# A change to a kernel

A Trainium2 kernel in raw Bass. Each change is traced through the code before it is run; then its result is given, and at the end why.

## The inputs

The reference program's inputs, by name, type and shape:

~~~text
x: float32 [3125, 64]
src: int32 [53125]
dst: int32 [53125]
edge_attr_16: float32 [53125, 16]
L0_gnn_W1: float32 [64, 64]
L0_gnn_b1: float32 [64]
L0_gnn_W2: float32 [64, 64]
L0_gnn_b2: float32 [64]
L0_gnn_gamma: float32 [64]
L0_gnn_beta: float32 [64]
L1_gnn_W1: float32 [64, 256]
L1_gnn_b1: float32 [256]
L1_gnn_W2: float32 [256, 256]
L1_gnn_b2: float32 [256]
L1_gnn_W3: float32 [256, 64]
L1_gnn_b3: float32 [64]
L2_gnn_enc_W: float32 [64, 64]
L2_gnn_enc_b: float32 [64]
L2_gnn_msg_W1: float32 [3, 144, 64]
L2_gnn_msg_b1: float32 [3, 64]
L2_gnn_msg_W2: float32 [3, 64, 64]
L2_gnn_msg_b2: float32 [3, 64]
L2_gnn_gru_Wih: float32 [3, 64, 192]
L2_gnn_gru_Whh: float32 [3, 64, 192]
L2_gnn_gru_bih: float32 [3, 192]
L2_gnn_gru_bhh: float32 [3, 192]
L2_gnn_ro_W1: float32 [64, 64]
L2_gnn_ro_b1: float32 [64]
L2_gnn_ro_W2: float32 [64, 64]
L2_gnn_ro_b2: float32 [64]
L3_gnn_W1: float32 [64, 64]
L3_gnn_a_src1: float32 [64]
L3_gnn_a_dst1: float32 [64]
L3_gnn_b1: float32 [64]
L3_gnn_W2: float32 [64, 64]
L3_gnn_a_src2: float32 [64]
L3_gnn_a_dst2: float32 [64]
L3_gnn_b2: float32 [64]
~~~

## The kernel

This version passes the check below. Parts that the changes do not touch are left out, as marked.

~~~python
from contextlib import ExitStack
import concourse.bass as bass
from concourse import mybir
F32 = mybir.dt.float32
I32 = mybir.dt.int32
I16 = mybir.dt.int16
BF16 = mybir.dt.bfloat16
ALU = mybir.AluOpType
ACT = mybir.ActivationFunctionType
AX = mybir.AxisListType
P = 128
N, E, D = 3125, 53125, 64
NT = -(-N // P)
NP = NT * P
COLS, GROUPS = 8, 4
SPAN = COLS * GROUPS
L = -(-E // P)
L = -(-L // SPAN) * SPAN
EP = P * L
NG = L // COLS
TRIPS = L // SPAN
# ... lines 22 to 27 stand in the diff
NC = -(-NP // CH)
BN_EPS = LN_EPS = 1e-5
SLOPE = 0.2
BIG = 1e30
NLAYER = 3
# ... lines 33 to 35 left out
NORM = [("std", "A"), ("norm", "V")]
PHASES = {
# ... lines 38 to 55 stand in the diff
    names = [name for name, _ in PHASES[phase]]
    return [(names[k], step - k) for step in range(NC + len(names) - 1) for k in reversed(range(len(names)))
# ... lines 58 to 68 left out
    def __init__(self, k, hot, width=D, fed=(0, 0, 0, 0), lent=(0, 0, 0, 0)):
        self.k, self.hot, self.width, self.u, self.fed, self.lent = k, hot, width, sum(hot), fed, lent
# ... lines 71 to 105 left out
EBANK = 6
# ... lines 107 to 111 left out
def slot_of(k, g):
    return (k * NG + g) % RING
def stores_before(k, g):
    return (k * NG + g) // RING
def tiles(c):
    return range(c * CH // P, min(NT, (c + 1) * CH // P))
def cols(c):
    return slice(c * CH, min(NP, (c + 1) * CH))
class Chain:
    def __init__(self, eng, sem):
        self.eng, self.sem, self.n = eng, sem, 0
    def link(self, ins):
        ins.then_inc(self.sem, 1)
        self.n += 1
        self.eng.wait_ge(self.sem, self.n)
# ... lines 127 to 130 left out
def build(nc, a, out):
    with ExitStack() as ctx:
        ctx.enter_context(nc.allow_non_contiguous_dma(reason="a few columns of one value per partition"))
        def sb(name, shape, dt=F32):
            return ctx.enter_context(nc.sbuf_tensor(name, shape, dt))
        def sem(name):
            return ctx.enter_context(nc.semaphore(name))
        def dram(name, shape, dt=F32):
# ... lines 139 to 152 left out
        FM = [big[:, PLACE[k] * NP:(PLACE[k] + 1) * NP] for k in range(8)]
        spans = sb("spans", [P, NP])
# ... lines 155 to 160 left out
        xN = sb("xN", [P, NT, D])
        nodes = sb("nodes", [P, NT * (W + WG)])
        yN = nodes[:, 0:NT * W].rearrange("p (t d) -> p t d", t=NT)
        gN = nodes[:, NT * W:].rearrange("p (t d) -> p t d", t=NT)
        ringG = sb("ringG", [P, RING, COLS * WG])
# ... lines 166 to 176 left out
        ident = sb("ident", [P, P])
# ... lines 178 to 184 left out
        has = sb("has", [P, NT])
# ... lines 186 to 192 stand in the diff
        end_i = sb("end_i", [P, NT], I32)
# ... lines 194 to 199 left out
        below = sb("below", [P, 2])
# ... lines 201 to 208 stand in the diff
        tails = sb("tails", [P, W + 2])
# ... lines 210 to 212 left out
        last_row = sb("last_row", [1, P])
# ... lines 214 to 227 stand in the diff
        w_e_parts = sb("w_e_parts", [P, 3, NLAYER * D], BF16)
        w_e_mix = sb("w_e_mix", [P, NLAYER * D], BF16)
        node_minus = sb("node_minus", [P, NT])
        b_pq = sb("b_pq", [P, NLAYER, 2 * D])
        w_m2 = sb("w_m2", [W, NLAYER, D])
        w_rz = sb("w_rz", [P, NLAYER, P])
# ... lines 234 to 242 stand in the diff
        def hot_of(way):
# ... lines 244 to 269 left out
        ps = ctx.enter_context(nc.psum_tensor("ps", [P, 8, 512], F32))
# ... lines 271 to 280 left out
        vchain = sem("vchain")
# ... lines 282 to 297 left out
        sums_in = [sem(f"sums_in{c}") for c in range(NC)]
# ... lines 299 to 302 left out
        maxima_ready, maxima_turned = sem("maxima_ready"), sem("maxima_turned")
# ... lines 304 to 309 stand in the diff
            return (done_a if WHO[name] == "A" else done_v), DONE_AT[name, c]
        src_d, dst_d, x_d, ef_d = a["src"], a["dst"], a["x"], a["edge_attr_16"]
# ... lines 312 to 317 stand in the diff
            return x[:, tiles(c).start:tiles(c).stop, 0:width]
        def rows_of(k, g):
            return ringG[:, slot_of(k, g), 0:COLS * PASSES[k].width]
# ... lines 321 to 326 stand in the diff
# ... lines 327 to 332 left out
        weight_loads = [
            (w01[:], a["L0_gnn_W1"]), (w02[:], a["L0_gnn_W2"]),
            (c0[:, 0:1], a["L0_gnn_b1"].unsqueeze(1)), (c0[:, 1:2], a["L0_gnn_b2"].unsqueeze(1)),
            (c0[:, 2:3], a["L0_gnn_gamma"].unsqueeze(1)), (c0[:, 3:4], a["L0_gnn_beta"].unsqueeze(1)),
            (w11[:], a["L1_gnn_W1"]), (w12[:], a["L1_gnn_W2"].rearrange("(k p) n -> p k n", p=P)),
# ... lines 338 to 344 stand in the diff
            (w_m2[0:D], a["L2_gnn_msg_W2"].rearrange("l k n -> k l n")),
# ... lines 346 to 349 left out
# ... lines 350 to 357 stand in the diff
            weight_loads.append((w_e[n * EF:(n + 1) * EF].rearrange("k (l n) -> k l n", l=NLAYER),
                                 a["L2_gnn_msg_W1"][:, 2 * D:, :].rearrange("l k n -> k l n")))
# ... lines 360 to 368 stand in the diff
        block = ctx.enter_context(nc.Block())
        @block.sync
        def _(sp):
# ... lines 372 to 492 left out
            for l in range(NLAYER):
# ... lines 494 to 496 left out
                for c in range(NC):
# ... lines 498 to 503 stand in the diff
# ... lines 504 to 508 left out
            for l in range(2):
                next_sources(5 + l)
                for c in range(NC):
                    sp.wait_ge(*done(f"gh{l}", c))
                    sp.dma_start(chunk_of(tab[5 + l], c), chunk(gN, c, WG)).then_inc(table_out, 16)
                    sp.dma_start(chunk_of(adtab[l], c), chunk(adN, c, 2)).then_inc(adtab_out, 16)
# ... lines 515 to 518 left out
                for i in range(TRIPS):
# ... lines 520 to 526 stand in the diff
                                 yN[:, t.start:t.stop, 0:D]).then_inc(out_done, 16)
            sp.dma_start(out[full * P:N], yN[0:N - full * P, full, 0:D]).then_inc(out_done, 16)
            sp.wait_ge(out_done, 16 * (-(-full * P // CH) + 1))
# ... lines 530 to 598 left out
        def _(act):
# ... lines 600 to 671 left out
            def drain(out_ap, in_ap, fn, bias=0.0):
                return nc.scalar.activation(out_ap, in_ap, fn, bias=bias)
            def run_wave(phase, work):
                for name, c in wave(phase):
                    if WHO[name] == "A":
                        if is_filled(name):
                            act.wait_ge(*FILL(name, c))
                        work[name](c, cols(c)).then_inc(done_a, 1)
            def bank(c, lo=0, hi=D):
                n = cols(c)
# ... lines 682 to 693 stand in the diff
                nc.scalar.copy(hot_stage_h[n][:], hot_stage[n][:]).then_inc(hot_src_made, 1)
# ... lines 695 to 701 left out
            act.dma_start(sums_w[EP:EP + 1, :], zeros[0:1, 0:WG]).then_inc(zeros_out, 16)
            act_pass(0)
# ... lines 704 to 715 stand in the diff
                                                           scale=bn[:, 5:6]),
                "l0_std": std("l0_back")})
            act_pass(1)
            run_wave("gin1", {
                "l1_T": turn_to(FM[0]),
                "l1_w1a": lambda c, n: drain(FM[1][:, n], bank(c, 0, P), ACT.Relu, c1[:, 0:1]),
# ... lines 722 to 731 stand in the diff
                    drain(FM[4][D:P, n], bank(c), ACT.Sigmoid, b_z[0:D, l, 0:1])
                    return drain(FM[3][D:P, n], bank(c, D, P), ACT.Sigmoid, b_r[D:P, l, 0:1])
                def new_value(c, n, l=l):
                    act.wait_ge(*done(f"cell{l}", c))
                    return drain(FM[5][D:P, n], FM[5][D:P, n], ACT.Tanh, b_n[D:P, l, 0:1])
# ... lines 737 to 754 stand in the diff
            link = chain.link
            def wide(value, width=D):
                return value.unsqueeze(2).to_broadcast([P, value.shape[1], width])
            def leaky(out_ap, in_ap):
                return v.scalar_tensor_tensor(out_ap, in_ap, SLOPE, in_ap, ALU.mult, ALU.max)
            def banked(c, width=D):
                return ps[:, c, :].rearrange("p (t d) -> p t d", d=P)[:, 0:len(tiles(c)), 0:width]
            def run_wave(phase, work):
                for name, c in wave(phase):
                    if WHO[name] == "V":
                        work[name](c).then_inc(done_v, 1)
                        v.wait_ge(*done(name, c))
# ... lines 767 to 775 left out
            def start_piece(k, i, q):
# ... lines 777 to 781 left out
# ... lines 782 to 787 stand in the diff
                    v.wait_ge(bank_done, BANKS_BEFORE[k] + i * way.banks)
            def make_tile(k, i, q, x):
                way, m = PASSES[k], k * TRIPS + i
                if x < len(way.mine(q)):
                    t = way.mine(q)[x]
                    ins = v.tensor_scalar(hot_of(way)[t], src_hot[m % 2][:, 0:way.u * P], node_f[:, t:t + 1], None,
# ... lines 794 to 892 left out
            def attend_trip(l, i):
# ... lines 894 to 896 left out
                for j in range(GROUPS):
# ... lines 898 to 915 left out
                    for u in range(COLS):
# ... lines 917 to 921 left out
                        ins = v.scalar_tensor_tensor(rows[:, u, 1:WG], before, expo[:, g % 2, 0, u:u + 1],
# ... lines 923 to 926 left out
                        else:
# ... lines 928 to 943 stand in the diff
                    v.wait_ge(*done(prefix + "_std", c))
                    r = rstd[:, t.start:t.stop]
                    link(v.reciprocal(r, r))
                    return v.tensor_tensor(chunk(dst, c), chunk(yN, c), wide(r), ALU.mult)
                return go
            def back(name):
# ... lines 950 to 956 stand in the diff
                    v.wait_ge(sums_in[c], 16 * len(tiles(c)) * (k + 1))
                    v.wait_ge(*FILL(name, c))
                    link(v.tensor_tensor(chunk(yN, c), chunk(gN, c), banked(c), ALU.add))
                    return extra(c)
                return go
            def add_x(c):
                return v.tensor_tensor(chunk(yN, c), chunk(yN, c), chunk(xN, c), ALU.add)
            def message_table(l):
                def go(c):
                    v.wait_ge(*FILL(f"pq{l}", c))
                    return v.tensor_tensor(chunk(pq, c, P), banked(c, P), b_pq[:, l, :].unsqueeze(1).to_broadcast(
                        [P, len(tiles(c)), P]), ALU.add)
                return go
# ... lines 970 to 975 left out
# ... lines 976 to 981 stand in the diff
# ... lines 982 to 1027 left out
            v.tensor_scalar(last_row[:], pen_row[:, 1:P + 1], -1.0, None, ALU.is_lt).then_inc(lasts_ready, 1)
# ... lines 1029 to 1034 stand in the diff
            link(v.tensor_tensor(w_e[:], w_e[:], w_e_parts[:, 0], ALU.subtract))
            link(v.tensor_copy(w_e_parts[:, 1], w_e[:]))
            v.tensor_tensor(w_e_parts[:, 2], w_e[:], w_e_parts[:, 1], ALU.subtract).then_inc(w_e_split, 1)
# ... lines 1038 to 1050 left out
            link(v.tensor_scalar(FM[1], FM[1], tail[:, 0:1], None, ALU.is_le))
# ... lines 1052 to 1078 stand in the diff
            link(v.tensor_tensor(bn[:, 6:7], bn[:, 0:1], bn[:, 5:6], ALU.mult))
            v.tensor_tensor(bn[:, 7:8], c0[:, 3:4], bn[:, 6:7], ALU.subtract).then_inc(bn_scale_ready, 1)
# ... lines 1081 to 1084 left out
            for i in range(TRIPS):
                pooled_trip(1, i)
                if i < 8:
# ... lines 1088 to 1094 left out
                    v.tensor_tensor(ef_parts[:, 2], raw, ef_parts[:, 1], ALU.subtract).then_inc(ef_split, 1)
# ... lines 1096 to 1116 stand in the diff
                v.wait_ge(q_row_in, 16 * (l + 1))
                v.wait_ge(q_in[0], 16 * (l * (NG // QRING) + 1))
                for u in range(COLS):
                    link(running(2 + l, 0, u, ringQ[:, 0, :], q_row[:, l, :]))
# ... lines 1121 to 1129 stand in the diff
                    n = cols(c)
# ... lines 1131 to 1134 left out
                def state(c, l=l):
                    v.wait_ge(*done(f"tanh{l}", c))
                    n = cols(c)
                    h, x = STATE[:, n], FM[5][D:P, n]
# ... lines 1139 to 1150 stand in the diff
                v.wait_ge(ad_row_in, 16 * (l + 1))
                link(v.tensor_tensor_scan(ad_e[:, :, 0], same[:], ad_e[:, :, 0], ad_row[:, l, 0:1], ALU.mult, ALU.add))
                make_unit(k, 1)
# ... lines 1154 to 1161 stand in the diff
                v.tensor_tensor_scan(car_row[:, 1, ::-1], pen_row[:, 1:P + 1][:, ::-1], car_row[:, 0, ::-1], -BIG,
# ... lines 1163 to 1167 left out
                v.wait_ge(tail_scale, l + 1)
# ... lines 1169 to 1209 stand in the diff
            def run_wave(phase, work):
                names = [name for name, _ in PHASES[phase]]
                for name, c in wave(phase):
                    if is_filled(name):
                        k = names.index(name)
                        if k:
                            pe.wait_ge(*done(names[k - 1], c))
                        work[name](c).then_inc(filled, 1)
            def carries(tails, width=D):
                def go(c):
                    for j, t in enumerate(tiles(c)):
                        mm = pe.matmul(ps[:, c, j * P:j * P + width], spans[:, t * P:(t + 1) * P], tails,
                                       start=True, stop=True)
                    return mm
                return go
            def turn(source, width=D):
                def go(c):
                    for j, t in enumerate(tiles(c)):
# ... lines 1228 to 1239 stand in the diff
                    for q, (wt, x) in enumerate(pairs):
                        mm = pe.matmul(ps[0:rows, c, 0:n.stop - n.start], wt, x[:, n], start=(q == 0),
                                       stop=(q == len(pairs) - 1))
                    return mm
                return go
            def node_product(x, wt, width):
                def go(c):
                    for j, t in enumerate(tiles(c)):
                        mm = pe.matmul(ps[:, c, j * P:j * P + width], x[:, t * P:(t + 1) * P], wt, start=True,
                                       stop=True)
                    return mm
                return go
# ... lines 1252 to 1322 left out
            pe.transpose(ps[0:1, 7, 0:P], flag[:, 4:5], ident[:]).then_inc(pens_turned, 1)
            pe.wait_ge(lasts_ready, 1)
            pe.transpose(ps[:, 7, 0:1], last_row[:], ones[0:1, :]).then_inc(lasts_turned, 1)
# ... lines 1326 to 1335 stand in the diff
                fetch_unit(1, trip_of(i))
            pe.wait_ge(summed, 2 * NG)
            run_wave("gin1", {
                "l1_carry": carries(last_row_of(1)), "l1_T": turn(yN),
# ... lines 1340 to 1360 stand in the diff
            for l in range(2):
# ... lines 1362 to 1367 left out
                pe.transpose(ps[0:1, 7, 0:P], running_max[:, L:L + 1], ident[:]).then_inc(maxima_turned, 1)
# ... lines 1369 to 1376 stand in the diff
# ... lines 1377 to 1397 left out
~~~

## The check

Each version is built for the chip and then run in the instruction-level simulator with its race detector on. The run must end, and the outputs must be finite and agree with the reference within bounds. A version can fail by a data race, a semaphore race, a deadlock, NaN or inf, wrong values, a read of memory that it has not written, or a refusal by the build. The simulator fills memory that was never written with NaN and refuses most reads of bytes that still belong to an earlier tile. The race detector takes semaphore waits and drains, with what follows from them, as order. Queue order serves between TensorE's matmuls and transposes, except in the row-tile case below; on another engine it does not order a compute instruction's write after an earlier compute instruction's read, whatever the distance. It also counts as data races, when nothing orders them, two engines on one PSUM bank and 32-partition quadrant, reads included; two matmuls from different row tiles of one tiling mode into one bank and quadrant; and two Pool instructions in which different Q7 cores both read or both write the same 16 partitions, the cores being counted from each operand's start partition. A wait on an engine's compute instruction covers its earlier compute instructions. Most reads of SBUF or PSUM bytes last written under another tensor's name are refused, padding included.

## Change 1, to the kernel above

~~~diff
--- before.py
+++ after.py
@@ -22,6 +22,7 @@
 RING, QRING, ERING = 8, 4, 4
 W = D + 1
 WG = D + 2
+WX = D + 3
 HID = 256
 EF = 16
 CH = 512
@@ -38,18 +39,18 @@
     "gin0": [("l0_carry", "V"), ("l0_T", "A"), ("l0_w1", "A"), ("l0_w2", "A"), ("l0_stats", "V")],
     "gin0_end": [("l0_bn", "A"), ("l0_back", "V")] + [("l0_" + n, w) for n, w in NORM],
     "gin1": [("l1_carry", "V"), ("l1_T", "A"), ("l1_w1a", "A"), ("l1_w1b", "A"), ("l1_w2a", "A"), ("l1_w2b", "A"),
-             ("l1_w3", "A"), ("l1_back", "V")] + [("l1_" + n, w) for n, w in NORM]
-            + [("l2_T", "A"), ("enc", "A"), ("pq0", "V")],
+             ("l1_back", "V")] + [("l1_" + n, w) for n, w in NORM] + [("l2_T", "A"), ("pq0", "V")],
+    "enc": [("enc", "A")],
 }
 for _l in range(NLAYER):
-    PHASES[f"gru{_l}"] = [(f"carry{_l}", "V"), (f"T{_l}", "A"), (f"agg{_l}", "A"), (f"rz{_l}", "A"),
+    PHASES[f"gru{_l}"] = [(f"T{_l}", "A"), (f"agg{_l}", "A"), (f"rz{_l}", "A"),
                           (f"cell{_l}", "V"), (f"tanh{_l}", "A"), (f"state{_l}", "V")]
     PHASES[f"gru{_l}"] += ([(f"pq{_l + 1}", "V")] if _l < NLAYER - 1 else
-                           [("ro1", "A"), ("ro2", "A"), ("l2_back", "V")] + [("l2_" + n, w) for n, w in NORM]
-                           + [("gT0", "A"), ("gh0", "V")])
-PHASES["gat0"] = [("gmax0", "V"), ("gexp0", "A"), ("gmix0", "V"), ("gT1", "A"), ("gh1", "V")]
-PHASES["gat1"] = [("gmax1", "V"), ("gexp1", "A"), ("gmix1", "V")] + [("l3_" + n, w) for n, w in NORM]
-UNFILLED = ("std", "norm", "tanh", "state", "gmix", "gexp", "stats", "bn")
+                           [("ro1", "A"), ("l2_back", "V")] + [("l2_" + n, w) for n, w in NORM]
+                           + [("gT0", "A"), ("gh0", "A")])
+PHASES["gat0"] = [("gtop0", "V"), ("gexp0", "A"), ("gmix0", "V"), ("gT1", "A"), ("gh1", "A")]
+PHASES["gat1"] = [("gtop1", "V"), ("gexp1", "A"), ("gmix1", "V")]
+UNFILLED = ("std", "norm", "tanh", "state", "gtop", "gmix", "gexp", "stats", "bn")
 def is_filled(name):
     return not any(u in name for u in UNFILLED)
 def wave(phase):
@@ -186,7 +187,6 @@
         no_edge = sb("no_edge", [P, NT])
         deg = sb("deg", [P, NT])
         tmp = sb("tmp", [P, NT])
-        tmp2 = sb("tmp2", [P, NT])
         top = sb("top", [P, NT])
         gap3 = sb("gap3", [P, NT, 3])
         start_i = sb("start_i", [P, NT], I32)
@@ -201,8 +201,10 @@
         flag = sb("flag", [P, 6])
         stat = sb("stat", [P, NT])
         rstd = sb("rstd", [P, NT])
+        eps = sb("eps", [P, 1])
         adN = sb("adN", [P, NT, 2])
-        self_s = sb("self_s", [P, NT])
+        three = sb("three", [P, NT, 3])
+        top_beside = sb("top_beside", [P, NT])
         pair = sb("pair", [P, 2, 2, COLS])
         expo = sb("expo", [P, 2, 2, COLS])
         alpha = sb("alpha", [P, COLS])
@@ -214,14 +216,17 @@
         val_row = sb("val_row", [1, P])
         car_row = sb("car_row", [1, 2, P])
         bn = sb("bn", [D, 8])
-        bn_chunk = sb("bn_chunk", [D, 4, NC])
+        bn_chunk = sb("bn_chunk", [D, NC, 6])
         w01, w02 = sb("w01", [D, D]), sb("w02", [D, D])
         c0 = sb("c0", [D, 4])
         w11 = sb("w11", [D, HID])
         w12 = sb("w12", [P, 2, HID])
         w13 = sb("w13", [P, 2, D])
         c1 = sb("c1", [P, 4])
-        c13 = sb("c13", [D, 1])
+        b13 = sb("b13", [1, 4, D])
+        ones_row = sb("ones_row", [1, P])
+        centre = sb("centre", [D, D])
+        off_mean = sb("off_mean", [P, 4])
         enc_w, enc_b = sb("enc_w", [D, P]), sb("enc_b", [P, 1])
         w_pq = sb("w_pq", [P, NLAYER, 2 * D])
         w_e = sb("w_e", [P, NLAYER * D])
@@ -234,9 +239,12 @@
         w_n = sb("w_n", [P, NLAYER, P])
         b_z, b_r = sb("b_z", [P, NLAYER, 2]), sb("b_r", [P, NLAYER, 2])
         b_n = sb("b_n", [P, NLAYER, 2])
-        ro1, ro2, c_ro = sb("ro1", [P, D]), sb("ro2", [D, D]), sb("c_ro", [D, 2])
+        ro1, ro2, c_ro = sb("ro1", [P, W]), sb("ro2", [W, D]), sb("c_ro", [W, 1])
+        ew_pq = sb("ew_pq", [D, 2 * D])
         gw = sb("gw", [D, 2, D])
-        g_src, g_dst, g_b = sb("g_src", [P, 2, D]), sb("g_dst", [P, 2, D]), sb("g_b", [P, 2, D])
+        gwx = sb("gwx", [D, 2, WX])
+        g_a = sb("g_a", [D, 2, 3])
+        g_b0, g_b1 = sb("g_b0", [D, 1]), sb("g_b1", [P, D])
         def split_of(way):
             return FM[7].bitcast(BF16)[:, 0:NT * 3 * way.width].rearrange("p (t j) -> p t j", t=NT)
         beyond = big[:, 6 * NP:8 * NP]
@@ -304,6 +312,9 @@
         carries_ready, carries_turned = sem("carries_ready"), sem("carries_turned")
         tail_gap, tail_scale, tails_ready = sem("tail_gap"), sem("tail_scale"), sem("tails_ready")
         bn_scale_ready, bn_done = sem("bn_scale_ready"), sem("bn_done")
+        spread_ready, spread_done = sem("spread_ready"), sem("spread_done")
+        prep_filled, prep_drained = sem("prep_filled"), sem("prep_drained")
+        deg_ready, carried, node_weighted, normed = sem("deg_ready"), sem("carried"), sem("node_weighted"), sem("normed")
         out_done = sem("out_done")
         OPEN = 8
         def done(name, c):
@@ -312,6 +323,9 @@
         FILL = lambda name, c: (filled, FILLED_AT[name, c])
         STATE = FM[1][D:P]
         pq = FM[6].rearrange("p (t d) -> p t d", t=NT)
+        turned = FM[2][:, 0:3 * D]
+        enc_wide = FM[2][:, 3 * D:3 * D + P]
+        before_part = FM[7][:, 0:NT * W].rearrange("p (t d) -> p t d", d=W)
         def chunk_of(table, c):
             return table.rearrange("(t p) d -> p t d", p=P)[:, tiles(c).start:tiles(c).stop]
         def chunk(x, c, width=D):
@@ -321,6 +335,8 @@
         def last_row_of(k):
             w = PASSES[k].width
             return rows_of(k, NG - 1)[:, (COLS - 1) * w:]
+        def last_row_wide(k):
+            return ringG[:, slot_of(k, NG - 1), (COLS - 1) * D:COLS * D + 1]
         ef_raw_d = ef_d.rearrange("f (h x) -> (f h) x", h=8)
         def ef_mix_d(k):
             return ef_mix[k * EF:(k + 1) * EF].rearrange("f (h x) -> (f h) x", h=8)
@@ -338,7 +354,6 @@
             (w13[:], a["L1_gnn_W3"].rearrange("(k p) n -> p k n", p=P)),
             (c1[:, 0:1], a["L1_gnn_b1"][0:P].unsqueeze(1)), (c1[:, 1:2], a["L1_gnn_b1"][P:HID].unsqueeze(1)),
             (c1[:, 2:3], a["L1_gnn_b2"][0:P].unsqueeze(1)), (c1[:, 3:4], a["L1_gnn_b2"][P:HID].unsqueeze(1)),
-            (c13[:], a["L1_gnn_b3"].unsqueeze(1)),
             (enc_w[:, D:P], a["L2_gnn_enc_W"]), (enc_b[D:P], a["L2_gnn_enc_b"].unsqueeze(1)),
             (w_pq[D:P, :, 0:D], a["L2_gnn_msg_W1"][:, 0:D, :].rearrange("l k n -> k l n")),
             (w_pq[D:P, :, D:2 * D], a["L2_gnn_msg_W1"][:, D:2 * D, :].rearrange("l k n -> k l n")),
@@ -350,8 +365,9 @@
             (b_r[D:P, :, 0], bih[:, :, 0]), (b_r[D:P, :, 1], bhh[:, :, 0]),
             (b_z[0:D, :, 0], bih[:, :, 1]), (b_z[0:D, :, 1], bhh[:, :, 1]),
             (b_n[D:P, :, 0], bih[:, :, 2]), (b_n[D:P, :, 1], bhh[:, :, 2]),
-            (ro1[D:P], a["L2_gnn_ro_W1"]), (ro2[:], a["L2_gnn_ro_W2"]),
-            (c_ro[:, 0:1], a["L2_gnn_ro_b1"].unsqueeze(1)), (c_ro[:, 1:2], a["L2_gnn_ro_b2"].unsqueeze(1)),
+            (ro1[D:P, 0:D], a["L2_gnn_ro_W1"]), (ro2[0:D], a["L2_gnn_ro_W2"]),
+            (c_ro[0:D, 0:1], a["L2_gnn_ro_b1"].unsqueeze(1)), (ro2[D:W], a["L2_gnn_ro_b2"].unsqueeze(0)),
+            (g_b0[:], a["L3_gnn_b1"].unsqueeze(1)), (g_b1[:], a["L3_gnn_b2"].partition_broadcast(P)),
             (b_pq[:, :, D:2 * D], a["L2_gnn_msg_b1"].partition_broadcast(P)),
         ]
         for n in range(len(COMBOS)):
@@ -360,9 +376,11 @@
         for l in range(2):
             weight_loads += [
                 (gw[:, l, :], a[f"L3_gnn_W{l + 1}"]),
-                (g_src[:, l, :], a[f"L3_gnn_a_src{l + 1}"].partition_broadcast(P)),
-                (g_dst[:, l, :], a[f"L3_gnn_a_dst{l + 1}"].partition_broadcast(P)),
-                (g_b[:, l, :], a[f"L3_gnn_b{l + 1}"].partition_broadcast(P))]
+                (g_a[:, l, 0:1], a[f"L3_gnn_a_src{l + 1}"].unsqueeze(1)),
+                (g_a[:, l, 1:2], a[f"L3_gnn_a_dst{l + 1}"].unsqueeze(1)),
+                (g_a[:, l, 2:3], a[f"L3_gnn_a_src{l + 1}"].unsqueeze(1))]
+        for j in range(4):
+            weight_loads.append((b13[:, j, :], a["L1_gnn_b3"].unsqueeze(0)))
         def lent_by(m):
             return len(TILES) * sum(any(PASSES[n // TRIPS].lent) for n in range(m + 1)) if any(
                 PASSES[m // TRIPS].lent) else 0
@@ -498,6 +516,8 @@
                     sp.wait_ge(*done(f"pq{l}", c))
                     sp.dma_start(chunk_of(tab[2 + l], c), chunk(pq, c)).then_inc(table_out, 16)
                     sp.dma_start(chunk_of(qtab[l], c), chunk(pq, c, 2 * D)[:, :, D:]).then_inc(qtable_out, 16)
+                if l == 0:
+                    sp.wait_ge(*FILL("enc", NC - 1))
                 feed_unit(2 + l, 0)
                 sp.wait_ge(q_scattered, 16 * NT * (l + 1))
                 sp.wait_ge(split_ready, 3 + l)
@@ -520,7 +540,7 @@
                     trip(5 + l, i)
             full = N // P
             for c in range(NC):
-                sp.wait_ge(*done("l3_norm", c))
+                sp.wait_ge(normed, c + 1)
                 t = range(tiles(c).start, min(tiles(c).stop, full))
                 if len(t):
                     sp.dma_start(out[t.start * P:t.stop * P].rearrange("(t p) d -> p t d", p=P),
@@ -682,12 +702,20 @@
                 return ps[lo:hi, c, 0:n.stop - n.start]
             def turn_to(array, rows=D):
                 return lambda c, n: drain(array[0:rows, n], bank(c, 0, rows), ACT.Copy)
+            def deviation(out_ap, squares):
+                return nc.scalar.activation(out_ap, squares, ACT.Sqrt, bias=eps[:], scale=1.0 / D)
             def std(prev):
                 def go(c, n):
                     act.wait_ge(*done(prev, c))
                     t = tiles(c)
-                    return drain(rstd[:, t.start:t.stop], stat[:, t.start:t.stop], ACT.Sqrt)
+                    return deviation(rstd[:, t.start:t.stop], stat[:, t.start:t.stop])
                 return go
+            def turned_banks(c, lo, hi):
+                return ps[:, c, :].rearrange("p (t d) -> p t d", d=P)[:, 0:len(tiles(c)), lo:hi]
+            def attention_table(c, n):
+                nc.scalar.copy(chunk(gN, c, W), turned_banks(c, 0, W))
+                nc.scalar.copy(chunk(adN, c, 2), turned_banks(c, W, WX))
+                return nc.scalar.copy(chunk(yN, c), turned_banks(c, 1, W))
             act.sem_inc(evicted, OPEN)
             for n in range(len(HOT_SETS)):
                 act.wait_ge(hot_src_in, 16 * len(HOT_SETS))
@@ -704,12 +732,22 @@
             act.wait_ge(weights_in, 16 * len(weight_loads))
             for q in range(len(TILES)):
                 act.wait_ge(hot_kept[q], 16 * TRIPS)
+            act.wait_ge(prep_filled, 1)
+            nc.scalar.copy(turned[:, 0:D], ps[:, 7, 0:D]).then_inc(prep_drained, 1)
+            nc.scalar.copy(turned[0:D, D:3 * D], ps[0:D, 7, D:3 * D]).then_inc(prep_drained, 1)
+            nc.scalar.activation(enc_wide[D:P], ident[D:P, :], ACT.Identity, bias=enc_b[D:P], scale=0.0
+                                 ).then_inc(prep_drained, 1)
+            act.wait_ge(prep_filled, 2)
+            nc.scalar.copy(ew_pq[:], ps[0:D, 7, 3 * D:3 * D + P])
+            for l in range(2):
+                nc.scalar.copy(gwx[:, l, 0:1], ps[0:D, 6, 4 * l:4 * l + 1])
+                nc.scalar.copy(gwx[:, l, W:WX], ps[0:D, 6, 4 * l + 1:4 * l + 3])
             run_wave("gin0", {
                 "l0_T": turn_to(FM[0]),
                 "l0_w1": lambda c, n: drain(FM[1][0:D, n], bank(c), ACT.Relu, c0[:, 0:1]),
                 "l0_w2": lambda c, n: drain(FM[2][0:D, n], bank(c), ACT.Identity, c0[:, 1:2])})
             act.wait_ge(bn_scale_ready, 1)
-            nc.scalar.activation(bn[:, 3:4], bn[:, 2:3], ACT.Sqrt).then_inc(bn_done, 1)
+            nc.scalar.activation(bn[:, 3:4], bn[:, 1:2], ACT.Sqrt, bias=eps[0:D]).then_inc(bn_done, 1)
             act.wait_ge(bn_scale_ready, 2)
             run_wave("gin0_end", {
                 "l0_bn": lambda c, n: nc.scalar.activation(FM[1][0:D, n], FM[2][0:D, n], ACT.Relu, bias=bn[:, 7:8],
@@ -722,10 +760,8 @@
                 "l1_w1b": lambda c, n: drain(FM[2][:, n], bank(c, 0, P), ACT.Relu, c1[:, 1:2]),
                 "l1_w2a": lambda c, n: drain(FM[3][:, n], bank(c, 0, P), ACT.Relu, c1[:, 2:3]),
                 "l1_w2b": lambda c, n: drain(FM[4][:, n], bank(c, 0, P), ACT.Relu, c1[:, 3:4]),
-                "l1_w3": lambda c, n: drain(FM[5][0:D, n], bank(c), ACT.Identity, c13[:]),
-                "l1_std": std("l1_back"),
-                "l2_T": turn_to(FM[0]),
-                "enc": lambda c, n: drain(STATE[:, n], bank(c, D, P), ACT.Identity, enc_b[D:P])})
+                "l1_std": std("l1_back"), "l2_T": turn_to(FM[0])})
+            run_wave("enc", {"enc": lambda c, n: drain(STATE[:, n], bank(c, D, P), ACT.Identity, enc_b[D:P])})
             for l in range(NLAYER):
                 act_pass(2 + l)
                 def gates(c, n, l=l):
@@ -737,18 +773,26 @@
                 run_wave(f"gru{l}", {
                     f"T{l}": turn_to(FM[0], W), f"agg{l}": lambda c, n: drain(FM[1][0:D, n], bank(c), ACT.Copy),
                     f"rz{l}": gates, f"tanh{l}": new_value,
-                    "ro1": lambda c, n: drain(FM[2][0:D, n], bank(c), ACT.Relu, c_ro[:, 0:1]),
-                    "ro2": lambda c, n: drain(FM[3][0:D, n], bank(c), ACT.Identity, c_ro[:, 1:2]),
-                    "l2_std": std("l2_back"), "gT0": turn_to(FM[0])})
+                    "ro1": lambda c, n: drain(FM[2][0:W, n], bank(c, 0, W), ACT.Relu, c_ro[:, 0:1]),
+                    "l2_std": std("l2_back"), "gT0": turn_to(FM[0]), "gh0": attention_table})
             for l in range(2):
                 act_pass(5 + l)
                 act.wait_ge(tail_gap, l + 1)
                 nc.scalar.activation(tail_max[:, 1:2], tail_max[:, 1:2], ACT.Exp).then_inc(tail_scale, 1)
                 def node_weights(c, n, l=l):
-                    act.wait_ge(*done(f"gmax{l}", c))
+                    act.wait_ge(*done(f"gtop{l}", c))
                     t = tiles(c)
-                    return drain(gap3[:, t.start:t.stop], gap3[:, t.start:t.stop], ACT.Exp)
-                run_wave(f"gat{l}", {f"gexp{l}": node_weights, "gT1": turn_to(FM[0]), "l3_std": std("gmix1")})
+                    drain(gap3[:, t.start:t.stop], gap3[:, t.start:t.stop], ACT.Exp).then_inc(node_weighted, 1)
+                    act.wait_ge(node_weighted, l * NC + c + 1)
+                    for j, x in enumerate(t):
+                        ins = nc.scalar.activation(before_part[:, x, :], ps[:, c, j * P:j * P + W], ACT.Copy,
+                                                   scale=gap3[:, x, 1:2])
+                    return ins
+                run_wave(f"gat{l}", {
+                    f"gexp{l}": node_weights,
+                    "gT1": lambda c, n: drain(FM[0][0:D, n], bank(c), ACT.Relu, g_b0[:]), "gh1": attention_table})
+            act.wait_ge(spread_ready, 1)
+            deviation(rstd[:], stat[:]).then_inc(spread_done, 1)
         @block.vector
         def _(v):
             chain = Chain(v, vchain)
@@ -782,6 +826,8 @@
                 if i == 0:
                     if q == 0 and k:
                         v.wait_ge(bank_done, BANKS_BEFORE[k])
+                    if q == 0 and k == 2:
+                        v.wait_ge(*FILL("enc", NC - 1))
                 elif q < len(TILES) - 1:
                     v.wait_ge(hot_used, (len(TILES) - 1) * (m - 1) + q + 1)
                 else:
@@ -928,16 +974,15 @@
                             ins.then_inc(summed, 1)
                         if ahead is not None and u % 2 == 0:
                             make_tile(k, ahead, j, 3 + u // 2)
-            def variance(c):
-                y, t = chunk(yN, c), tiles(c)
-                sq = chunk(FM[7][:, 0:NT * D].rearrange("p (t d) -> p t d", d=D), c)
-                st = stat[:, t.start:t.stop]
-                link(v.tensor_reduce(st, y, AX.X, ALU.add))
-                link(v.tensor_scalar(st, st, 1.0 / D, None, ALU.mult))
-                link(v.tensor_tensor(y, y, wide(st), ALU.subtract))
+            def mean_out(x, width=D):
+                st = off_mean[0:x.shape[0], 0:x.shape[1]]
+                link(v.tensor_reduce(st, x, AX.X, ALU.add))
+                link(v.scalar_tensor_tensor(x, st.unsqueeze(2).to_broadcast([x.shape[0], x.shape[1], width]), -1.0 / D, x,
+                                            ALU.mult, ALU.add))
+            def spread(c):
+                t, y, sq = tiles(c), chunk(yN, c), chunk(gN, c)
                 link(v.tensor_tensor(sq, y, y, ALU.mult))
-                link(v.tensor_reduce(st, sq, AX.X, ALU.add))
-                return v.tensor_scalar(st, st, 1.0 / D, LN_EPS, ALU.mult, ALU.add)
+                return v.tensor_reduce(stat[:, t.start:t.stop], sq, AX.X, ALU.add)
             def norm(prefix, dst):
                 def go(c):
                     t = tiles(c)
@@ -950,7 +995,7 @@
                 def go(c):
                     v.wait_ge(*FILL(name, c))
                     link(v.tensor_tensor(chunk(yN, c), chunk(xN, c), banked(c), ALU.add))
-                    return variance(c)
+                    return spread(c)
                 return go
             def node_sums(name, k, extra):
                 def go(c):
@@ -976,6 +1021,11 @@
             link(v.memset(w_n[D:P, :, 0:D], 0.0))
             link(v.memset(running_max[:, 0:1], -BIG))
             link(v.memset(pen_row[:], -BIG))
+            link(v.memset(ringG[:, :, COLS * D:COLS * D + 1], 0.0))
+            link(v.memset(ones_row[:], 1.0))
+            link(v.memset(eps[:], LN_EPS))
+            link(v.memset(ro1[D:P, D:W], 0.0))
+            link(v.memset(c_ro[D:W, :], 1.0))
             v.wait_ge(consts_made, 7)
             link(v.tensor_copy(node_f[:], node_i[:]))
             link(v.tensor_scalar(node_minus[:], node_f[:], -1.0, None, ALU.mult))
@@ -1029,6 +1079,13 @@
             v.wait_ge(lasts_turned, 1)
             link(v.tensor_copy(last_of[:], ps[:, 7, 0:1]))
             v.wait_ge(weights_in, 16 * len(weight_loads))
+            link(v.tensor_scalar(centre[:], ident[0:D, 0:D], -1.0 / D, None, ALU.add))
+            link(v.tensor_copy(gwx[:, :, 1:W], gw[:]))
+            mean_out(w13[:])
+            mean_out(b13[:])
+            mean_out(ro2[:].unsqueeze(1))
+            mean_out(gwx[:, 1:2, 1:W])
+            mean_out(g_b1[:].unsqueeze(1))
             link(v.tensor_tensor(b_z[0:D, :, 0], b_z[0:D, :, 0], b_z[0:D, :, 1], ALU.add))
             link(v.tensor_tensor(b_r[D:P, :, 0], b_r[D:P, :, 0], b_r[D:P, :, 1], ALU.add))
             link(v.tensor_copy(w_e_parts[:, 0], w_e[:]))
@@ -1052,27 +1109,14 @@
             v.scalar_tensor_tensor(spans[:], FM[6], tail[:, 1:2], FM[1], ALU.is_gt, ALU.mult).then_inc(prep_done, 1)
             pooled_trip(0, 12)
             def chunk_stats(c):
+                mean_out(chunk(xN, c))
                 v.wait_ge(*done("l0_w2", c))
-                n = slice(c * CH, min(N, (c + 1) * CH))
-                h, off = FM[2][0:D, n], FM[3][0:D, n]
-                link(v.tensor_reduce(bn_chunk[:, 0, c:c + 1], h, AX.X, ALU.add))
-                link(v.tensor_scalar(bn_chunk[:, 1, c:c + 1], bn_chunk[:, 0, c:c + 1], 1.0 / (n.stop - n.start), None,
-                                     ALU.mult))
-                link(v.tensor_scalar(off, h, bn_chunk[:, 1, c:c + 1], None, ALU.subtract))
-                link(v.tensor_tensor(off, off, off, ALU.mult))
-                return v.tensor_reduce(bn_chunk[:, 2, c:c + 1], off, AX.X, ALU.add)
-            link(v.memset(bn_chunk[:, 3, 0:NC - 1], float(CH)))
-            link(v.memset(bn_chunk[:, 3, NC - 1:NC], float(N - (NC - 1) * CH)))
+                return v.bn_stats(bn_chunk[:, c, :], FM[2][0:D, c * CH:min(N, (c + 1) * CH)])
+            v.wait_ge(prep_filled, 2)
+            link(v.tensor_tensor(b_pq[:, 0, :], b_pq[:, 0, :], ps[:, 7, 3 * D + P:3 * D + 2 * P], ALU.add))
             run_wave("gin0", {"l0_carry": node_sums("l0_carry", 0, add_x), "l0_stats": chunk_stats})
-            link(v.tensor_reduce(bn[:, 0:1], bn_chunk[:, 0, :], AX.X, ALU.add))
-            link(v.tensor_scalar(bn[:, 0:1], bn[:, 0:1], 1.0 / N, None, ALU.mult))
-            off = bn_chunk[:, 1, :]
-            link(v.tensor_scalar(off, off, bn[:, 0:1], None, ALU.subtract))
-            link(v.tensor_tensor(off, off, off, ALU.mult))
-            link(v.tensor_tensor(off, off, bn_chunk[:, 3, :], ALU.mult))
-            link(v.tensor_tensor(off, off, bn_chunk[:, 2, :], ALU.add))
-            link(v.tensor_reduce(bn[:, 1:2], off, AX.X, ALU.add))
-            v.tensor_scalar(bn[:, 2:3], bn[:, 1:2], 1.0 / N, BN_EPS, ALU.mult, ALU.add).then_inc(bn_scale_ready, 1)
+            link(v.bn_aggr(bn[:, 0:2], bn_chunk[:].rearrange("p c s -> p (c s)")))
+            v.sem_inc(bn_scale_ready, 1)
             v.wait_ge(bn_done, 1)
             link(v.reciprocal(bn[:, 4:5], bn[:, 3:4]))
             link(v.tensor_tensor(bn[:, 5:6], bn[:, 4:5], c0[:, 2:3], ALU.mult))
@@ -1096,21 +1140,6 @@
             v.wait_ge(table_out, 16 * NC)
             run_wave("gin1", {"l1_carry": node_sums("l1_carry", 1, add_x), "l1_back": back("l1_back"),
                               "l1_norm": norm("l1", xN), "pq0": message_table(0)})
-            def attention_table(l):
-                def go(c):
-                    v.wait_ge(*FILL(f"gh{l}", c))
-                    t = tiles(c)
-                    y, g, logits = chunk(yN, c), chunk(gN, c, WG), chunk(adN, c, 2)
-                    prod = chunk(FM[7][:, 0:NT * D].rearrange("p (t d) -> p t d", d=D), c)
-                    link(v.tensor_copy(y, banked(c)))
-                    link(v.tensor_copy(g[:, :, 1:W], y))
-                    link(v.memset(g[:, :, W:WG], 1.0))
-                    for o, vec in ((1, g_src), (0, g_dst)):
-                        link(v.tensor_tensor(prod, y, vec[:, l, :].unsqueeze(1).to_broadcast([P, len(t), D]),
-                                             ALU.mult))
-                        link(v.tensor_reduce(logits[:, :, o], prod, AX.X, ALU.add))
-                    return v.tensor_copy(g[:, :, 0], logits[:, :, 1])
-                return go
             for l in range(NLAYER):
                 split_table(2 + l, pq[:, :, 0:D])
                 make_unit(2 + l, 0)
@@ -1121,9 +1150,9 @@
                 make_unit(2 + l, 1)
                 for i in range(TRIPS):
                     message_trip(l, i)
-                def count_edges(c):
-                    t = tiles(c)
-                    return v.tensor_copy(yN[:, t.start:t.stop, D], deg[:, t.start:t.stop])
+                if l == NLAYER - 1:
+                    link(v.memset(gN[:, :, W:WG], 1.0))
+                v.tensor_copy(gN[:, :, D], deg[:]).then_inc(deg_ready, 1)
                 def cell(c, l=l):
                     v.wait_ge(*FILL(f"cell{l}", c))
                     v.wait_ge(*done(f"rz{l}", c))
@@ -1139,12 +1168,11 @@
                     link(v.tensor_tensor(h, h, x, ALU.subtract))
                     link(v.tensor_tensor(h, h, FM[4][D:P, n], ALU.mult))
                     return v.tensor_tensor(h, h, x, ALU.add)
-                run_wave(f"gru{l}", {f"carry{l}": node_sums(f"carry{l}", 2 + l, count_edges), f"cell{l}": cell,
-                                     f"state{l}": state, f"pq{l + 1}": message_table(l + 1),
-                                     "l2_back": back("l2_back"), "l2_norm": norm("l2", xN),
-                                     "gh0": attention_table(0)})
+                run_wave(f"gru{l}", {f"cell{l}": cell, f"state{l}": state, f"pq{l + 1}": message_table(l + 1),
+                                     "l2_back": back("l2_back"), "l2_norm": norm("l2", xN)})
             for l in range(2):
                 k = 5 + l
+                v.wait_ge(*done(f"gh{l}", NC - 1))
                 split_table(k, gN)
                 make_unit(k, 0)
                 v.wait_ge(ad_in, 16 * (l + 1))
@@ -1154,8 +1182,11 @@
                 for i in range(TRIPS):
                     attend_trip(l, i)
                 v.sem_inc(maxima_ready, 1)
-                link(v.tensor_tensor(self_s[:], adN[:, :, 0], adN[:, :, 1], ALU.add))
-                link(leaky(self_s[:], self_s[:]))
+                own, beside_it, itself = (three[:, :, x] for x in range(3))
+                link(v.tensor_tensor(itself, adN[:, :, 0], adN[:, :, 1], ALU.add))
+                link(leaky(itself, itself))
+                if l:
+                    link(v.tensor_tensor(xN[:], xN[:], g_b1[:].unsqueeze(1).to_broadcast([P, NT, D]), ALU.add))
                 v.wait_ge(maxima_turned, l + 1)
                 link(v.tensor_copy(val_row[:], ps[0:1, 7, 0:P]))
                 link(v.tensor_tensor_scan(car_row[:, 0], pen_row[:, 0:P], val_row[:], -BIG, ALU.add, ALU.max))
@@ -1169,41 +1200,40 @@
                 link(v.tensor_scalar(tails[:, 0:W], last_row_of(k)[:, 1:WG], tail_max[:, 1:2], None, ALU.mult))
                 link(v.tensor_tensor(tails[:, W:W + 1], tail_max[:, 0:1], last_of[:], ALU.mult))
                 v.tensor_copy(tails[:, W + 1:W + 2], last_of[:]).then_inc(tails_ready, 1)
-                def node_maxima(c, l=l, k=k):
+                v.wait_ge(carried, l + 1)
+                spanned = ps[:].rearrange("p c n -> p (c n)").rearrange("p (t d) -> p t d", d=P)[:, 0:NT]
+                link(v.tensor_scalar(beside_it, spanned[:, :, W + 1], BIG, -BIG, ALU.mult, ALU.add))
+                link(v.tensor_tensor(beside_it, beside_it, spanned[:, :, W], ALU.add))
+                link(v.tensor_tensor(top_beside[:], beside_it, itself, ALU.max))
+                def node_maxima(c, k=k, own=own):
                     v.wait_ge(sums_in[c], 16 * len(tiles(c)) * (k + 1))
-                    v.wait_ge(*FILL(f"gmax{l}", c))
                     t = slice(tiles(c).start, tiles(c).stop)
-                    spanned = banked(c, W + 2)
-                    link(v.tensor_tensor(tmp[:, t], no_edge[:, t], gN[:, t, 0], ALU.add))
-                    link(v.tensor_scalar(tmp2[:, t], spanned[:, :, W + 1], BIG, -BIG, ALU.mult, ALU.add))
-                    link(v.tensor_tensor(tmp2[:, t], tmp2[:, t], spanned[:, :, W], ALU.add))
-                    link(v.tensor_tensor(top[:, t], tmp[:, t], tmp2[:, t], ALU.max))
-                    link(v.tensor_tensor(top[:, t], top[:, t], self_s[:, t], ALU.max))
-                    link(v.tensor_tensor(gap3[:, t, 0], tmp[:, t], top[:, t], ALU.subtract))
-                    link(v.tensor_tensor(gap3[:, t, 1], tmp2[:, t], top[:, t], ALU.subtract))
-                    return v.tensor_tensor(gap3[:, t, 2], self_s[:, t], top[:, t], ALU.subtract)
+                    link(v.tensor_tensor(own[:, t], no_edge[:, t], gN[:, t, 0], ALU.add))
+                    link(v.tensor_tensor(top[:, t], own[:, t], top_beside[:, t], ALU.max))
+                    return v.tensor_tensor(gap3[:, t], three[:, t], wide(top[:, t], 3), ALU.subtract)
                 def attend(c, l=l):
                     v.wait_ge(*done(f"gexp{l}", c))
                     t = slice(tiles(c).start, tiles(c).stop)
                     y, rows = chunk(yN, c), gN[:, t, 1:WG]
-                    part = chunk(FM[7][:, 0:NT * W].rearrange("p (t d) -> p t d", d=W), c, W)
                     link(v.tensor_tensor(rows, rows, wide(gap3[:, t, 0], W), ALU.mult))
-                    link(v.tensor_tensor(part, banked(c, W), wide(gap3[:, t, 1], W), ALU.mult))
-                    link(v.tensor_tensor(rows, rows, part, ALU.add))
+                    link(v.tensor_tensor(rows, rows, before_part[:, t], ALU.add))
                     link(v.tensor_tensor(y, y, wide(gap3[:, t, 2]), ALU.mult))
                     link(v.tensor_tensor(y, y, gN[:, t, 1:W], ALU.add))
-                    link(v.tensor_tensor(tmp[:, t], gN[:, t, W], gap3[:, t, 2], ALU.add))
-                    link(v.tensor_scalar(tmp[:, t], tmp[:, t], 1e-16, None, ALU.add))
+                    link(v.scalar_tensor_tensor(tmp[:, t], gN[:, t, W], 1e-16, gap3[:, t, 2], ALU.add, ALU.add))
                     link(v.reciprocal(tmp[:, t], tmp[:, t]))
+                    if l == 0:
+                        link(v.memset(gN[:, t, W:WG], 1.0))
+                        return v.tensor_tensor(y, y, wide(tmp[:, t]), ALU.mult)
                     link(v.tensor_tensor(y, y, wide(tmp[:, t]), ALU.mult))
-                    link(v.tensor_tensor(y, y, g_b[:, l, :].unsqueeze(1).to_broadcast([P, len(tiles(c)), D]),
-                                         ALU.add))
-                    if l == 0:
-                        return v.tensor_scalar(y, y, 0.0, None, ALU.max)
                     link(add_x(c))
-                    return variance(c)
-                run_wave(f"gat{l}", {f"gmax{l}": node_maxima, f"gmix{l}": attend, "gh1": attention_table(1),
-                                     "l3_norm": norm("l3", yN)})
+                    return spread(c)
+                run_wave(f"gat{l}", {f"gtop{l}": node_maxima, f"gmix{l}": attend})
+            v.sem_inc(spread_ready, 1)
+            v.wait_ge(spread_done, 1)
+            link(v.reciprocal(rstd[:], rstd[:]))
+            for c in range(NC):
+                t = tiles(c)
+                v.tensor_tensor(chunk(yN, c), chunk(yN, c), wide(rstd[:, t.start:t.stop]), ALU.mult).then_inc(normed, 1)
         @block.tensor
         def _(pe):
             pe.wait_ge(consts_made, 7)
@@ -1228,12 +1258,24 @@
                         mm = pe.transpose(ps[0:width, c, j * P:(j + 1) * P], source[:, t, 0:width], ident[:])
                     return mm
                 return go
-            def turn_back(source):
+            def gathered_turned(l):
                 def go(c):
+                    n = cols(c)
+                    pe.wait_ge(sums_in[c], 16 * len(tiles(c)) * (3 + l))
+                    pe.matmul(ps[0:W, c, 0:n.stop - n.start], last_row_wide(2 + l), spans[:, n], start=True, stop=False)
                     for j, t in enumerate(tiles(c)):
-                        mm = pe.transpose(ps[:, c, j * P:j * P + D], source[0:D, t * P:(t + 1) * P], ident[0:D, 0:D])
+                        mm = pe.matmul(ps[0:W, c, j * P:(j + 1) * P], gN[:, t, 0:W], ident[:], start=False, stop=True)
                     return mm
                 return go
+            def last_layer(c):
+                m = len(tiles(c))
+                pe.matmul(ps[:, c, :].rearrange("p (t d) -> p t d", d=P)[:, 0:m, 0:D], ones_row[:], b13[:, 0:m, :],
+                          start=True, stop=False)
+                for j, t in enumerate(tiles(c)):
+                    for x in range(2):
+                        mm = pe.matmul(ps[:, c, j * P:j * P + D], FM[3 + x][:, t * P:(t + 1) * P], w13[:, x, :],
+                                       start=False, stop=(x == 1))
+                return mm
             def product(pairs, rows=D):
                 def go(c):
                     n = cols(c)
@@ -1326,10 +1368,22 @@
             with pe.Fori(11, TRIPS) as i:
                 fetch_unit(0, trip_of(i))
             pe.wait_ge(weights_in, 16 * len(weight_loads))
+            pe.transpose(ps[:, 7, 0:D], enc_w[:], ident[0:D, 0:D])
+            for l in range(2):
+                mm = pe.transpose(ps[0:D, 7, (1 + l) * D:(2 + l) * D], gw[:, l, :], ident[0:D, 0:D])
+            mm.then_inc(prep_filled, 1)
+            pe.wait_ge(prep_drained, 3)
+            at = 3 * D
+            pe.matmul(ps[0:D, 7, at:at + P], turned[D:P, 0:D], w_pq[D:P, 0, :], start=True, stop=True)
+            for l in range(2):
+                pe.matmul(ps[0:D, 6, 4 * l:4 * l + 3], turned[0:D, (1 + l) * D:(2 + l) * D], g_a[:, l, :],
+                          start=True, stop=True)
+            pe.matmul(ps[:, 7, at + P:at + 2 * P], enc_wide[D:P, :], w_pq[D:P, 0, :], start=True, stop=True
+                      ).then_inc(prep_filled, 1)
             pe.wait_ge(summed, NG)
             run_wave("gin0", {"l0_carry": carries(last_row_of(0)), "l0_T": turn(yN),
                               "l0_w1": product([(w01[:], FM[0][0:D])]), "l0_w2": product([(w02[:], FM[1][0:D])])})
-            run_wave("gin0_end", {"l0_back": turn_back(FM[1])})
+            run_wave("gin0_end", {"l0_back": node_product(FM[1][0:D], centre[:], D)})
             pe.wait_ge(split_ready, 2)
             fetch_unit(1, trip_of(0), True)
             with pe.Fori(1, TRIPS) as i:
@@ -1340,21 +1394,21 @@
                 "l1_w1a": product([(w11[:, 0:P], FM[0][0:D])], P), "l1_w1b": product([(w11[:, P:HID], FM[0][0:D])], P),
                 "l1_w2a": product([(w12[:, 0, 0:P], FM[1]), (w12[:, 1, 0:P], FM[2])], P),
                 "l1_w2b": product([(w12[:, 0, P:HID], FM[1]), (w12[:, 1, P:HID], FM[2])], P),
-                "l1_w3": product([(w13[:, 0, :], FM[3]), (w13[:, 1, :], FM[4])]), "l1_back": turn_back(FM[5]),
-                "l2_T": turn(xN), "enc": product([(enc_w[:], FM[0][0:D])], P),
-                "pq0": node_product(STATE, w_pq[D:P, 0, :], 2 * D)})
+                "l1_back": last_layer, "l2_T": turn(xN), "pq0": node_product(FM[0][0:D], ew_pq[:], 2 * D)})
+            for c in range(NC):
+                pe.wait_ge(*done("pq0", c))
+            run_wave("enc", {"enc": product([(enc_w[:], FM[0][0:D])], P)})
             for l in range(NLAYER):
                 pe.wait_ge(split_ready, 3 + l)
                 if l == 0:
                     pe.wait_ge(w_e_in, 16 * len(COMBOS))
                 message_pass(l)
                 pe.wait_ge(summed, (3 + l) * NG)
-                work = {f"carry{l}": carries(last_row_of(2 + l)), f"T{l}": turn(yN, W),
-                        f"agg{l}": product([(w_m2[:, l, :], FM[0][0:W])]),
+                pe.wait_ge(deg_ready, l + 1)
+                work = {f"T{l}": gathered_turned(l), f"agg{l}": product([(w_m2[:, l, :], FM[0][0:W])]),
                         f"rz{l}": product([(w_rz[:, l, :], FM[1])], P), f"cell{l}": product([(w_n[:, l, :], FM[1])], P),
-                        "ro1": product([(ro1[D:P], STATE)]), "ro2": product([(ro2[:], FM[2][0:D])]),
-                        "l2_back": turn_back(FM[3]), "gT0": turn(xN),
-                        "gh0": node_product(FM[0][0:D], gw[:, 0, :], D)}
+                        "ro1": product([(ro1[D:P], STATE)], W), "l2_back": node_product(FM[2][0:W], ro2[:], D),
+                        "gT0": turn(xN), "gh0": node_product(FM[0][0:D], gwx[:, 0, :], WX)}
                 if l < NLAYER - 1:
                     work[f"pq{l + 1}"] = node_product(STATE, w_pq[D:P, l + 1, :], 2 * D)
                 run_wave(f"gru{l}", work)
@@ -1369,8 +1423,10 @@
                 pe.wait_ge(carries_ready, l + 1)
                 pe.transpose(ps[:, 7, 0:1], car_row[:, 1, :], ones[0:1, :]).then_inc(carries_turned, 1)
                 pe.wait_ge(tails_ready, l + 1)
-                run_wave(f"gat{l}", {f"gmax{l}": carries(tails[:], W + 2), "gT1": turn(yN),
-                                     "gh1": node_product(FM[0][0:D], gw[:, 1, :], D)})
+                for c in range(NC):
+                    mm = carries(tails[:], W + 2)(c)
+                mm.then_inc(carried, 1)
+                run_wave(f"gat{l}", {"gT1": turn(yN), "gh1": node_product(FM[0][0:D], gwx[:, 1, :], WX)})
 _LAID_OUT = ("x", "src", "dst", "edge_attr_16")
 def kernel(**inputs):
     import numpy as np
~~~

### Trace

1. The diff in order.
- Constants and PHASES: WX=67. l1_w3, carry, ro2 and gmax go, gtop arrives, enc becomes its own phase, and gh moves to A.
- Buffers: tmp2, self_s, c13, g_src, g_dst and g_b go. eps, three, top_beside, b13, ones_row, centre, off_mean, ew_pq, gwx, g_a, g_b0 and g_b1 come; bn_chunk is reshaped and ro1, ro2, c_ro are resized.
- Semaphores: spread_*, prep_filled, prep_drained, deg_ready, carried, node_weighted, normed.
- Views: turned and enc_wide in FM[2], before_part in FM[7], last_row_wide in ringG.
- Loads follow the new buffers. Sync waits for the enc fill and for normed.
- ACT: deviation, attention_table, prep copies from banks 7 and 6, the enc wave, node_weights reading PSUM, a final deviation.
- V: mean_out, spread, bn_stats/bn_aggr, the b_pq update from bank 7, deg into gN, whole-PSUM `spanned`, gtop, final scaling.
- PE: gathered_turned, last_layer, the prep products, the enc wave after pq0, carries for all chunks before the gat wave.

2. Hidden aggregation. `last_row_wide` takes ring columns 448:513, so 65 columns. Is column 512 written? `memset(ringG[:, :, COLS * D:COLS * D + 1], 0.0)` zeroes it, and passes 0 to 4 at the default width D write 0:512 only. Chunk 0: the first matmul fills [65, 512] with start=True, then four identity products add to 128 columns each. Chunk 6: n = 3072:3200, one product. `gN[:, :, D]` holds deg, and PE waits `deg_ready >= l+1` and `sums_in[c] >= 16*len*(3+l)`, which is k+1 for k=2+l. Values and order agree.

3. last_layer. ones_row [1,128] against b13 [1,m,64] gives [128,m,64] in bank c; m is 4, or 1 for chunk 6. The FM[3] and FM[4] products then accumulate with start=False. The only start=True comes first, so no has_written bit of a live group is cleared; the Trainium skill's PSUM page says that flag clears the bank's bits over the written quadrants. Centred w13 and b13 give the zero mean that spread assumes.

4. Does gin0 keep the mean correct? xN is centred in l0_stats for chunk c, after l0_carry of c has used it raw; l0_back uses `centre`, I - 1/D, which removes the mean of the branch. Later xN values are normalised outputs. For gat1, gwx[:,1,1:W] and g_b1 are centred, while the logit columns are products of raw gw. Sound.

5. Batch norm: chunks of 512, the last 3072:3125 = 53 columns. bn_stats writes six values per chunk, and bn_aggr takes 42 and gives mean and variance in bn[:,0:2]. ACT reads bn[:,1:2] with eps after `bn_scale_ready`, incremented after the linked aggr. Closed.

6. Logit columns: turned holds gw transposed; its product with g_a = (src, dst, src) goes to bank 6 columns 4l:4l+3. Column 0 goes to gwx 0 and columns 1:3 to gwx 65:67 = (dst, src), which matches adN. Widths reach 67 in a 128 slot.

7. Readout: ro1 column 64 is zero and c_ro[64] is 1, so FM[2] row 64 is relu(1)=1 and multiplies ro2 row 64, the bias. Start partition 64 for one row is fine.

8. Prep on bank 7. PE transposes into columns 0:192 and increments prep_filled to 1. ACT copies them and makes enc_wide, taking prep_drained to 3. PE waits `prep_drained, 3`, so the change from row tile 0 (the transposes) to row tile 64 (`turned[D:P]`) in this bank is separated by a wait. PE then writes bank 7 columns 192:320 on partitions 0:64, bank 6 columns 0:7, and bank 7 columns 320:448 on all partitions; the last increments prep_filled to 2. All columns end at 448, inside 512.

9. Who reads bank 7 after prep_filled = 2? On ACT: `act.wait_ge(prep_filled, 2)` then `nc.scalar.copy(ew_pq[:], ps[0:D, 7, 3 * D:3 * D + P])`, bank 7, quadrants 0 and 1. On V: `v.wait_ge(prep_filled, 2)` then `b_pq[:, 0, :] + ps[:, 7, 3 * D + P:3 * D + 2 * P]`, bank 7, quadrants 0 to 3. Columns 192:320 and 320:448 are disjoint, yet bank and quadrants 0, 1 are common.

10. Is there an order between them? ACT copies ew_pq directly after its wait, with no increment on that copy. Between its `prep_filled` wait and its read V waits on nothing from ACT; the earlier ACT signals it could have taken, or PE's completion, cover only prep_drained = 3, which precedes the second fill. In the other direction, ACT waits for nothing of V's after V's `prep_filled` read: its first such wait can only come in the gin0 wave, after the copy. Both stretches are printed whole. The two reads are unordered. The Trainium skill's PSUM page counts ScalarE-read against VectorE-read on one bank and quadrant as a collision even at disjoint columns, and the check counts it as a data race.

11. enc phase. PE waits pq0 for every chunk before refilling. After enc, ACT drains banks 0 to 6, while PE goes on to `split_ready, 3` and message_pass. V and sync wait `FILL("enc", NC-1)`, the PE fill, not done_a. Whether message_pass holds PE until ACT has drained stands in left-out lines, so this stays a second, undecided suspicion of the same kind.

12. gh0 and gh1: V waits `done(gh{l}, NC-1)` before split_table, and ACT's gN, adN and yN writes come in one order before that increment. The carries loop has no fill wait, but comes after tails_ready. before_part: V waits gexp done; it reads gap3 after node_weighted has reached l*NC+c+1. The final rstd and normed chain is a clean handover.

13. Weighing. New operands look legal, and no cycle of waits shows: prep_filled 1, prep_drained 3, prep_filled 2 run forward. Numbers agree. The collision of step 9 arises before gin0 on every schedule as an unordered pair and needs no hidden line; the enc drain would come later. The forecast is a data race on PSUM bank 7 between the ew_pq copy on ACT and the b_pq addition on V.

Verdict before the run: it fails with a data race (chance of passing: 6 in 100).

### Result

The version failed with a data race.

~~~text
PsumBankConflict: PSUM bank conflict (core 0): DVE READ(ps) and the earlier Activation READ(ps) both use PSUM bank 7, partitions 0-31, and nothing orders them: the earlier instruction is Activation instruction #243 and engine DVE is only synchronized with Activation instructions through #242.
Prior Instruction I-10600 : ACT TensorCopy wait:S[prep_filled]>=2 out=[dt.float32@ew_pq_set:[[128, 64], [1, 128]]] in=[dt.float32@ps_set+3776:[[4096, 64], [1, 128]]] 
Current Instruction I-16329 : DVE TensorTensor wait:S[prep_filled]>=2 out=[dt.float32@b_pq_set:[[384, 128], [1, 128]]] in=[dt.float32@b_pq_set:[[384, 128], [1, 128]], dt.float32@ps_set+3904:[[4096, 128], [1, 128]]] op=AluOpType.add  update:S[vchain]++1
~~~

## Trying a fix

Steps 9 and 10 found this: Activation #243, I-10600, is the `ew_pq` copy; DVE I-16329 is the `b_pq` addition, ordered only through #242. The repair must signal that copy to V. The `enc` drains of step 11 likely need PE to wait likewise.

~~~diff
--- before.py
+++ after.py
@@ -739,5 +739,5 @@
                                  ).then_inc(prep_drained, 1)
             act.wait_ge(prep_filled, 2)
-            nc.scalar.copy(ew_pq[:], ps[0:D, 7, 3 * D:3 * D + P])
+            nc.scalar.copy(ew_pq[:], ps[0:D, 7, 3 * D:3 * D + P]).then_inc(prep_drained, 1)
             for l in range(2):
                 nc.scalar.copy(gwx[:, l, 0:1], ps[0:D, 6, 4 * l:4 * l + 1])
@@ -1114,4 +1114,5 @@
                 return v.bn_stats(bn_chunk[:, c, :], FM[2][0:D, c * CH:min(N, (c + 1) * CH)])
             v.wait_ge(prep_filled, 2)
+            v.wait_ge(prep_drained, 4)
             link(v.tensor_tensor(b_pq[:, 0, :], b_pq[:, 0, :], ps[:, 7, 3 * D + P:3 * D + 2 * P], ALU.add))
             run_wave("gin0", {"l0_carry": node_sums("l0_carry", 0, add_x), "l0_stats": chunk_stats})
@@ -1399,4 +1400,5 @@
                 pe.wait_ge(*done("pq0", c))
             run_wave("enc", {"enc": product([(enc_w[:], FM[0][0:D])], P)})
+            pe.wait_ge(*done("enc", NC - 1))
             for l in range(NLAYER):
                 pe.wait_ge(split_ready, 3 + l)
~~~

The fourth `prep_drained` increment completes the `ew_pq` copy before V reads bank 7. It follows PE's wait for 3 through `prep_filled`, so that wait stays safe. The new PE wait holds message_pass until every `enc` bank is drained; ACT's drains need only fills already issued, so no cycle appears. Faults in left-out passes or in the later gat phases may still have been hidden, but the printed orders look sound. Chance of passing: 77 in 100.

The patched version stopped with an error in the simulator.

~~~text
RuntimeError: I-33803: start=False matmul into ps outside an open accumulation group in that PSUM bank (none started, already stopped, or the data belongs to another group): missing start=True?
~~~

### A second try, on top of the first

The bank 7 collision is gone; a fault it hid now shows. I-33803 is a `start=False` matmul in a bank whose group is not open. The message names no line, but the change brings two such sequences. In `last_layer` one wide matmul opens all tiles, and `stop=(x == 1)` already closes at j = 0, so the j = 1 products come after a stop. `gathered_turned` repeats the slip: `stop=True` on each identity product, one `start=True` before the loop. Chunks 0 to 5 hold four tiles, so both reach it. Each tile needs a group of its own: opened, added to and closed on its 128-column slot before the next opens, as `carries` closes each tile. Moving only the last stop would also serve if one group may span unequal regions; groups per tile need no such assumption.

~~~diff
--- before.py
+++ after.py
@@ -1262,16 +1262,14 @@
             def gathered_turned(l):
                 def go(c):
-                    n = cols(c)
                     pe.wait_ge(sums_in[c], 16 * len(tiles(c)) * (3 + l))
-                    pe.matmul(ps[0:W, c, 0:n.stop - n.start], last_row_wide(2 + l), spans[:, n], start=True, stop=False)
                     for j, t in enumerate(tiles(c)):
+                        pe.matmul(ps[0:W, c, j * P:(j + 1) * P], last_row_wide(2 + l), spans[:, t * P:(t + 1) * P],
+                                  start=True, stop=False)
                         mm = pe.matmul(ps[0:W, c, j * P:(j + 1) * P], gN[:, t, 0:W], ident[:], start=False, stop=True)
                     return mm
                 return go
             def last_layer(c):
-                m = len(tiles(c))
-                pe.matmul(ps[:, c, :].rearrange("p (t d) -> p t d", d=P)[:, 0:m, 0:D], ones_row[:], b13[:, 0:m, :],
-                          start=True, stop=False)
                 for j, t in enumerate(tiles(c)):
+                    pe.matmul(ps[:, c, j * P:j * P + D], ones_row[:], b13[:, j, :], start=True, stop=False)
                     for x in range(2):
                         mm = pe.matmul(ps[:, c, j * P:j * P + D], FM[3 + x][:, t * P:(t + 1) * P], w13[:, x, :],
~~~

Every `start=False` product now follows its own opener on the same region, and each stop comes before the next start. A later start clears the bank's written bits but not its data, so finished tiles keep their sums. Operands and values stay the same, j stays below 4 in `b13`, and the counted last matmul is unchanged. What remains is a later fault in the gru or gat phases, which the run may not have reached. Chance of passing: 77 in 100.

The patched version passed the check.

The run confirms that the patched version ends without a collision or a refused group; it was not run on a chip. The bank 7 race is cured; the second try answers the simulator's rule on groups and may change no sum on a chip. It changed `last_layer` and `gathered_turned` together, and the message names no line. "The repair must signal that copy to V" is too strong: a wait of ACT for V's addition, placed before the copy, would order the two reads as well. V's kept `prep_filled` wait adds nothing to `prep_drained, 4`. The `enc` wait guesses at left-out lines, and no run tested it alone. "Each tile needs a group of its own" is too strong: one group stopped after the last tile breaks no printed rule. The single wide openers are given up.

## Why change 1 failed

The deciding rule is the check's own: two engines on one PSUM bank and quadrant, reads included, need an order. Before the change neither read existed, as `ew_pq` and the prep products are new and `b_pq` took nothing from PSUM.

A chip would meet this fault whenever the reads overlap in time. The Trainium skill's PSUM page measures ScalarE-read with VectorE-read on one bank and quadrant as a collision that raises an error and mostly returns wrong data to the readers.

The second fault falls under the simulator's rule, as its message puts it for this matmul: the `start=False` matmuls here need an open group in their bank. Before the change, `product` and `carries` stopped each group at its own last matmul. That page says the chip's `last_mm` flag has no observable effect. If `stop` sets that flag, the early stops would not have changed a sum there.

This kernel was not run on a chip.

The trace in hindsight. The forecast of a data race on bank 7 was right, and steps 9 and 10 decided it. The first run stopped there, so it did not test what PE does later.

Step 2's "Values and order agree" holds for the sums and the waits but misses the group that the simulator follows: after the first tile's `stop=True`, the next `start=False` product has no open group. Step 3 checked only the clearing by `start=True` and missed the same early stop in `last_layer`. Step 13 then called the new operands legal without counting the stops. Step 2's "passes 0 to 4 at the default width D write 0:512 only" rests on left-out lines.

Step 11 left open whether PE refills banks before ACT has drained `enc`. No run settles it. The patched version adds `pe.wait_ge(*done("enc", NC - 1))` and so does not have that doubt; whether the wait was needed was not run on its own.

To carry over. When a change lets two engines access one PSUM bank and 32-partition quadrant, in whatever columns, check that something orders one access after the other; a producer's semaphore that both wait for does not. Two reads, by ScalarE and VectorE, collide there too. Where one `start=True` serves several tiles, check too, for the simulator, that no `stop=True` comes before the last product of that group.
